# A change to a kernel

A Trainium2 kernel in raw Bass. Each change is traced through the code before it is run; then its result is given, and at the end why.

## The inputs

From the reference program:

~~~python
kernel_name = 'mk_sandwich_d1_jaxref_r4_cadaa4'
_drawn_inputs = setup_inputs
def setup_inputs(seed: int=0):
    np.random.seed(seed)
    _w = jnp.asarray
    def _L0_attn_setup():
        import math
        import jax, jax.numpy as jnp
        import numpy as np
        D_MODEL = 512
        NUM_HEADS = 16
        D_HEAD = D_MODEL // NUM_HEADS
        THETA = 10000.0
        def _rope_tables(seq_len, d_head):
            idx = jnp.arange(0, d_head, 2, dtype=jnp.float32)
            inv_freq = THETA ** (-idx / d_head)
            angles = jnp.arange(seq_len, dtype=jnp.float32)[:, None] * inv_freq[None, :]
            return (jnp.cos(angles), jnp.sin(angles))
        def _apply_rope(x, cos, sin):
            B, H, S, d = x.shape
            xp = x.reshape(B, H, S, d // 2, 2)
            xe, xo = (xp[..., 0], xp[..., 1])
            rot = jnp.stack([xe * cos - xo * sin, xe * sin + xo * cos], axis=-1)
            return rot.reshape(B, H, S, d)
        key = jax.random.key(seed)
        k_x, k_q, k_k, k_v, k_o = jax.random.split(key, 5)
        std = math.sqrt(2.0 / (D_MODEL + D_MODEL))
        x = jax.random.normal(k_x, (4, 512, D_MODEL), dtype=jnp.float32)
        Wq = jax.random.normal(k_q, (D_MODEL, D_MODEL), dtype=jnp.float32) * std
        Wk = jax.random.normal(k_k, (D_MODEL, D_MODEL), dtype=jnp.float32) * std
        Wv = jax.random.normal(k_v, (D_MODEL, D_MODEL), dtype=jnp.float32) * std
        Wo = jax.random.normal(k_o, (D_MODEL, D_MODEL), dtype=jnp.float32) * std
        return {'x': x, 'Wq': Wq, 'Wk': Wk, 'Wv': Wv, 'Wo': Wo}
    _L0_attn_in = _L0_attn_setup()
    def _L0_ffn_setup():
        import jax, jax.numpy as jnp
        import numpy as np
        E = 64
        K = 8
        D = 512
        F = 128
        FS = 128
        key = jax.random.key(seed)
        ks = jax.random.split(key, 9)
        s = 0.02
        return {'x': jax.random.normal(ks[0], (2, 256, D), jnp.float32), 'router_w': jax.random.normal(ks[1], (E, D), jnp.float32) * s, 'Wg': jax.random.normal(ks[2], (E, F, D), jnp.float32) * s, 'Wu': jax.random.normal(ks[3], (E, F, D), jnp.float32) * s, 'Wd': jax.random.normal(ks[4], (E, D, F), jnp.float32) * s, 'Wsg': jax.random.normal(ks[5], (FS, D), jnp.float32) * s, 'Wsu': jax.random.normal(ks[6], (FS, D), jnp.float32) * s, 'Wsd': jax.random.normal(ks[7], (D, FS), jnp.float32) * s, 'Wse': jax.random.normal(ks[8], (1, D), jnp.float32) * s}
    _L0_ffn_in = _L0_ffn_setup()
    _d = {'L0_attn_x': _L0_attn_in['x'], 'L0_attn_Wq': _L0_attn_in['Wq'], 'L0_attn_Wk': _L0_attn_in['Wk'], 'L0_attn_Wv': _L0_attn_in['Wv'], 'L0_attn_Wo': _L0_attn_in['Wo'], 'L0_ffn_router_w': _L0_ffn_in['router_w'], 'L0_ffn_Wg': _L0_ffn_in['Wg'], 'L0_ffn_Wu': _L0_ffn_in['Wu'], 'L0_ffn_Wd': _L0_ffn_in['Wd'], 'L0_ffn_Wsg': _L0_ffn_in['Wsg'], 'L0_ffn_Wsu': _L0_ffn_in['Wsu'], 'L0_ffn_Wsd': _L0_ffn_in['Wsd'], 'L0_ffn_Wse': _L0_ffn_in['Wse']}
    _x0 = _d['L0_attn_x']
    _d['L0_attn_x'] = jax.random.normal(jax.random.fold_in(jax.random.key(seed), 1), (4, 512, 512), dtype=_x0.dtype)
    del _x0
    return _d
def setup_inputs(seed=0):
    import zlib
    import numpy as np
    out = dict(_drawn_inputs(seed))
    spreads = {}
    factors = {}
    for name, (base, spread) in spreads.items():
        noise = np.random.default_rng([zlib.crc32(name.encode()), seed]).standard_normal(out[name].shape)
        drawn = base * np.exp(spread * noise) if base else spread * noise
        out[name] = jnp.asarray(drawn.astype(out[name].dtype))
    for name, factor in factors.items():
        out[name] = (out[name] * factor).astype(out[name].dtype)
    return out
~~~

## The kernel

This version passes the check below. Parts that the changes do not touch are left out, as marked.

~~~python
from contextlib import ExitStack
import numpy as np
import concourse.bass as bass
from concourse import mybir
FP32 = mybir.dt.float32
FP16 = mybir.dt.float16
INT32 = mybir.dt.int32
ACT = mybir.ActivationFunctionType
ALU = mybir.AluOpType
AX = mybir.AxisListType
P = 128
B, S, D = 4, 512, 512
H, DH = 16, 32
E, K, F = 64, 8, 128
THETA = 10000.0
EPS = 1e-5
TB = S // P
TILES = B * TB
DC = D // P
HG = P // DH
G = H // HG
QKV = 3 * P
UNITS = H * TB
GU = UNITS // G
GATEUP = 2 * F
MASKED = -1.0e38
SCALE = float(DH) ** -0.5
WCOLS = DC * GATEUP + D
NW = 8
XROW = D + E
HIGH = (B * S * K + E * (P - 1)) // P + 1
RING = 8
STEPS = {"proj": (0, 4, 8, 12), "qkt": (4, 8, 12, 15)}
LAST_STEPS = {"xt": (0, 2, 4, 6), "proj": (2, 5, 8, 11), "qkt": (7, 9, 12, 15)}
NORM_X_AT = (2 * GU + 13, 2 * GU + 15, 3 * GU + 1, 3 * GU + 3)
def misc_steps(g, s, last):
    if g == G - 1 and last:
        return []
    steps = STEPS if g < G - 1 else LAST_STEPS
    return [(kind, t) for t in range(TB) for kind in steps if steps[kind][t] == s]
def sandwich_kernel(nc, x, wqkv, wo, router, experts, rope, mask, headmask, ident, before, ones, upto, below,
                    steps, count, token, out):
    ctx = ExitStack()
    with ctx:
        def sb(name, shape, dtype=FP32):
            return ctx.enter_context(nc.sbuf_tensor(name, shape, dtype))
        def sem(name):
            return ctx.enter_context(nc.semaphore(name))
        x_sb = sb("x_sb", [P, TILES, D])
        attn_t = sb("attn_t", [P, TILES, G, P])
        x2_t = sb("x2_t", [P, DC, B * S])
# ... lines 52 to 65 left out
        logits = sb("logits", [P, TILES, E + 1])
        stats = sb("stats", [P, TILES, 6])
        moments = sb("moments", [P, TILES, 2])
        rstd = sb("rstd", [P, TILES])
        small = sb("small", [P, 4, 8])
        top = sb("top", [P, TILES, K])
# ... lines 72 to 85 left out
        big = sb("big", [P, NW * WCOLS])
        wqkv_sb = big[:, 0:DC * G * QKV].rearrange("p (c g n) -> p c g n", c=DC, g=G)
        x_t = big[:, 6144:8192].rearrange("p (c n) -> p c n", c=DC)
        q_pad = big[:, 8192:12288].rearrange("p (a h n) -> p a h n", a=2, h=HG)
        w_ring = big[:, :].rearrange("p (r n) -> p r n", r=NW)
        work = sb("work", [P, 5120])
# ... lines 92 to 121 left out
        y_shared = attn_t[:, :, :, :].rearrange("p t g n -> p t (g n)")
        neg_max = sb("neg_max", [P, 4])
        den = sb("den", [P, 4])
        rden = sb("rden", [P, 4])
        x2_rows = nc.dram_tensor("x2_rows", (B * S, XROW), FP32).ap()
        sum_rows = [nc.dram_tensor(f"sum_rows{p}", (B * S, D), FP32).ap() for p in range(2)]
        ps = ctx.enter_context(nc.psum_tensor("ps", [P, 8, 512], FP32))
        s_bank = [ps[:, i, :] for i in range(3)]
        pt_bank = [ps[:, 4 + i, :] for i in range(2)]
        av_bank = ps[:, 6, :]
        turn_bank = ps[:, 3, :]
        qkv_bank = ps[:, 7, :]
        NIN = 14
        s_in = [sem(f"s_in{i}") for i in range(NIN)]
        s_xin = [sem(f"s_xin{i}") for i in range(B)]
        s_moments = sem("s_moments")
        s_ln = sem("s_ln")
        s_std = sem("s_std")
        s_xn = sem("s_xn")
        s_xt_ps = sem("s_xt_ps")
        s_xt = sem("s_xt")
        s_qkv_ps = sem("s_qkv_ps")
        s_qkv = sem("s_qkv")
        s_rtmp = sem("s_rtmp")
        s_rope = sem("s_rope")
        s_qkt_ps = sem("s_qkt_ps")
        s_qkt = sem("s_qkt")
        s_scored = sem("s_scored")
        s_masked = sem("s_masked")
# ... lines 151 to 218 left out
        s_gather = [sem(f"s_gather{p}") for p in range(2)]
        s_scatter = [sem(f"s_scatter{p}") for p in range(2)]
        s_sums = [sem(f"s_sums{p}") for p in range(4)]
        block = ctx.enter_context(nc.Block())
        x_v = x.rearrange("(t p) d -> p t d", p=P)
        out_v = out.rearrange("(t p) d -> p t d", p=P)
        sums_v = [r.rearrange("(t p) d -> p t d", p=P) for r in sum_rows]
        x2_v = x2_rows.rearrange("(t p) d -> p t d", p=P)
        LOADS = [(ident_sb[:, :], ident), (rope_sb[:, :, :], rope), (hmask_sb[:, :], headmask),
                 (mask_sb[:, :], mask), (wo_sb[:, :, :], wo), (router_sb[:, :, :], router),
                 (before_sb[:, :], before), (ones_sb[:, :], ones), (upto_sb[:, :], upto), (below_sb[:, :], below),
                 (steps_sb[:, :], steps), (count_sb[:, :], count), (token_sb[:, :], token)]
        I_IDENT, I_ROPE, I_HMASK, I_MASK, I_WO, I_ROUTER, I_BEFORE, I_ONES, I_UPTO, I_BELOW, I_STEPS, I_COUNT, I_TOKEN, I_WQKV = range(14)
        def every_batch(eng, body):
            with eng.Fori(0, B - 1) as b:
                body(b, False)
            body(B - 1, True)
        def attention_roots(i):
            return i + 1 + max(i - 2, 0)
        def residual_roots(i):
            return min(i + 3, TILES) + i + 1
        @block.sync
        def _(sp):
            sp.dma_start(x_sb[:, 0:TB, :], x_v[:, 0:TB, :]).then_inc(s_xin[0], 16)
            sp.dma_start(ident_sb[:, :], ident).then_inc(s_in[I_IDENT], 16)
            sp.dma_start(wqkv_sb[:, :, :, :], wqkv).then_inc(s_in[I_WQKV], 16)
            for i in range(1, len(LOADS)):
                sp.dma_start(*LOADS[i]).then_inc(s_in[i], 16)
            for b in range(1, B):
                sp.dma_start(x_sb[:, b * TB:(b + 1) * TB, :], x_v[:, b * TB:(b + 1) * TB, :]).then_inc(s_xin[b], 16)
            sp.wait_ge(s_attn, B * G * TB)
            for r in range(NW - 1):
                sp.dma_start(w_ring[:, r, :], experts[r]).then_inc(s_wl[r], 16)
            sp.dma_start(w_ring[:, NW - 1, :], experts[E]).then_inc(s_ws, 16)
            for i in range(TILES):
                sp.wait_ge(s_x2, i + 1)
                sp.dma_start(x2_v[:, i, 0:D], xn[:, i % 2, :]).then_inc(s_x2d[i % 2], 16)
            sp.wait_ge(s_comb, 1)
            with nc.allow_non_contiguous_dma(reason="64 weights beside each row"):
                sp.dma_start(x2_v[:, :, D:XROW], prob_e).then_inc(s_combd, 16)
            sp.wait_ge(s_sdn, TILES)
            sp.dma_start(w_ring[:, NW - 1, :], experts[NW - 1]).then_inc(s_wl[NW - 1], 16)
            for r in range(NW):
                sp.wait_ge(s_wl[r], 16)
                sp.sem_inc(s_ready, 1)
            sp.wait_ge(s_tables, 4)
            with sp.Fori(0, E // NW - 1) as j:
                for r in range(NW):
                    end = sp.value_load(ends_i[0:1, bass.ts(j * NW + r, 1)], min_val=1, max_val=HIGH)
                    sp.wait_ge(s_dn, end)
                    sp.dma_start(w_ring[:, r, :], experts[j * NW + (r + NW)]).then_inc(s_wl[r], 16)
                    if r >= 2:
                        sp.wait_ge(s_wl[r - 2], (j + 2) * 16)
                        sp.sem_inc(s_ready, 1)
                for r in range(NW - 2, NW):
                    sp.wait_ge(s_wl[r], (j + 2) * 16)
                    sp.sem_inc(s_ready, 1)
            pairs = sp.value_load(pairs_i[0:1, 1:2], min_val=HIGH // 2 - TILES * 2, max_val=HIGH // 2 - 1)
            for p in range(2):
                sp.wait_ge(s_scatter[p], (pairs + (3 - p)) * 16)
            for b in range(B):
                if b >= 2:
                    sp.wait_ge(s_sum, (b - 1) * TB)
                for p in range(2):
                    sp.dma_start(sums[:, b % 2, p, :, :], sums_v[p][:, b * TB:(b + 1) * TB, :]).then_inc(s_sums[b], 16)
            for i in range(TILES):
                sp.wait_ge(s_fin, i + 1)
                sp.dma_start(out_v[:, i, :], x_sb[:, i, :]).then_inc(s_out, 16)
            sp.wait_ge(s_out, 16 * TILES)
        @block.gpsimd
        def _(pool):
            def rope_group_tile(i4, g, t):
                n = (i4 + g) * TB + t
                src = qkv[:, g % 2, t, 0:2 * P]
                pair = src.rearrange("p (h j e) -> p h j e", h=2 * HG, e=2)
                sin_pair = rope_sin[:, :].rearrange("p (h j e) -> p h j e", h=2 * HG, e=2)
                heads = src.rearrange("p (h d) -> p h d", h=2 * HG)
                cos = rope_sb[:, t, 0:DH].rearrange("p (o d) -> p o d", o=1).broadcast_to([P, 2 * HG, DH])
                nsin = rope_sb[:, t, DH:DH + 16].rearrange("p (o d) -> p o d", o=1).broadcast_to([P, 2 * HG, 16])
                psin = rope_sb[:, t, DH + 16:DH + 32].rearrange("p (o d) -> p o d", o=1).broadcast_to([P, 2 * HG, 16])
                pool.wait_ge(s_qkv, n + 1)
                pool.tensor_tensor(out=rope_cos[:, :].rearrange("p (h d) -> p h d", h=2 * HG), in0=heads,
                                   in1=cos, op=ALU.mult).then_inc(s_rtmp, 1)
                pool.tensor_tensor(out=sin_pair[:, :, :, 0], in0=pair[:, :, :, 1], in1=nsin,
                                   op=ALU.mult).then_inc(s_rtmp, 1)
                pool.tensor_tensor(out=sin_pair[:, :, :, 1], in0=pair[:, :, :, 0], in1=psin,
                                   op=ALU.mult).then_inc(s_rtmp, 1)
                pool.wait_ge(s_rtmp, (n + 1) * 3)
                pool.tensor_tensor(out=roped[:, t % 2, :], in0=rope_cos[:, :], in1=rope_sin[:, :],
                                   op=ALU.add).then_inc(s_rope, 1)
                pool.wait_ge(s_rope, n + 1)
            pool.memset(zeros, 0.0).then_inc(s_zero, 1)
            pool.wait_ge(s_in[I_ROPE], 16)
            for t in range(TB):
                rope_group_tile(0, 0, t)
            pool.wait_ge(s_zero, 1)
            for b in range(1, B):
                pool.wait_ge(s_xin[b], 16)
            for p in range(2):
                for half in range(2):
                    pool.dma_start(sums_v[p][:, 8 * half:8 * half + 8, :],
                                   zeros.rearrange("p c n -> p (c n)").rearrange("p (t n) -> p t n", n=D)).then_inc(s_scatter[p], 16)
            def batch(b, last):
                for g in range(1, G + (not last)):
                    for t in range(TB):
                        rope_group_tile(b * G, g, t)
            every_batch(pool, batch)
            for i in range(TILES):
                pool.wait_ge(s_stat, i + 1)
                pool.tensor_tensor(out=x_sb[:, i, :], in0=x_sb[:, i, :], in1=delta[:, i % 2, :],
                                   op=ALU.add).then_inc(s_x1, 1)
            for i in range(TILES):
                pool.wait_ge(s_up, i + 1)
# ... lines 332 to 335 left out
            def gather(p):
                pool.indirect_dma_start(rows[:, p, :], None, x2_rows,
                                        bass.IndirectOffsetOnAxis(ap=idx[:, p, 0:1], axis=0)).then_inc(s_gather[p], 16)
            def scatter(p):
                pool.indirect_dma_start(sum_rows[p], bass.IndirectOffsetOnAxis(ap=idx[:, p, 1:2], axis=0), y_sb[:, p, :],
                                        None, bounds_check=last_row, oob_is_err=False,
                                        compute_op=ALU.add).then_inc(s_scatter[p], 16)
            last_row = pool.to_reg(B * S - 1)
            for p in range(2):
# ... lines 345 to 366 left out
                    scatter(p)
            pool.wait_ge(s_y, pairs * 2 + 1)
            pool.sem_inc(s_issue, 1)
            scatter(0)
            for p in range(2):
                pool.wait_ge(s_gather[p], (pairs + 2) * 16)
            for i in range(TILES):
                pool.wait_ge(s_norm, i + 1)
                pool.tensor_tensor(out=x_sb[:, i, :], in0=x_sb[:, i, :], in1=y_shared[:, i, :],
                                   op=ALU.add).then_inc(s_fin, 1)
        @block.scalar
        def _(act):
            act.wait_ge(s_ln, 1)
            act.activation(rstd[:, :], moments[:, :, 1], ACT.Sqrt).then_inc(s_std, 1)
            def evac_xt(b4, t):
                act.wait_ge(s_xt_ps, b4 + t + 1)
                act.activation(x_t[:, :, bass.ts(t, P)], turn_bank.rearrange("p (c n) -> p c n", c=DC),
                               ACT.Copy).then_inc(s_xt, 1)
            def evac_qkv(i4, g, t):
                n = (i4 + g) * TB + t
                act.wait_ge(s_qkv_ps, n + 1)
                act.activation(qkv[:, g % 2, t, :], qkv_bank[:, 0:QKV], ACT.Copy).then_inc(s_qkv, 1)
            for t in range(TB):
                evac_xt(0, t)
                evac_qkv(0, 0, t)
            def exp(b, u):
                act.wait_ge(s_masked, b * UNITS + (u + 1))
                n = (u % GU // HG + 1) * P
                act.activation(probs[:, u % 4, 0:n], s_bank[u % 3][:, 0:n], ACT.Exp, bias=neg_max[:, u % 4:u % 4 + 1],
                               scale=-1.0, accum_out=den[:, u % 4:u % 4 + 1]).then_inc(s_exp, 1)
            def evac_pt(b, u):
                qt = u % GU // HG
                act.wait_ge(s_turned, b * UNITS + (u + 1))
                act.activation(probs_t[:, u % 8, 0:qt + 1, :],
                               pt_bank[u % 2].rearrange("p (k n) -> p k n", k=TB)[:, 0:qt + 1, :],
                               ACT.Copy).then_inc(s_pt, 1)
            def evac_attn(b, n):
                g, qt = divmod(n, TB)
                act.wait_ge(s_av, b * (G * TB) + (n + 1))
                act.activation(attn_t[:, b * TB + qt, g, :], av_bank[:, 0:P], ACT.Copy).then_inc(s_attn, 1)
            def batch(b, last):
                for u in range(3):
                    exp(b, u)
                for u in range(UNITS):
                    g, s = divmod(u, GU)
                    evac_pt(b, u)
                    if u + 3 < UNITS:
                        exp(b, u + 3)
                    if u % HG == 0 and u > 0:
                        evac_attn(b, u // HG - 1)
                    for kind, t in misc_steps(g, s, last):
                        if kind == "xt":
                            evac_xt((b + 1) * TB, t)
                        if kind == "proj":
                            evac_qkv(b * G, g + 1, t)
                evac_attn(b, G * TB - 1)
            every_batch(act, batch)
            for i in range(TILES + 5):
                if i < TILES:
                    act.wait_ge(s_var, attention_roots(i))
                    act.activation(small[:, i % 4, 2:3], small[:, i % 4, 1:2], ACT.Sqrt).then_inc(s_sq, 1)
                if 2 <= i < TILES + 2:
                    k = i - 2
                    act.wait_ge(s_var, residual_roots(k))
                    act.activation(small[:, k % 4, 6:7], small[:, k % 4, 5:6], ACT.Sqrt).then_inc(s_sq, 1)
                if i == 4:
                    for p in range(2):
# ... lines 434 to 463 left out
            def turned(t, p):
                need = act.value_load(weights_i[0:1, bass.ts(t, 1)], min_val=1, max_val=E)
                act.wait_ge(s_ready, need)
                act.wait_ge(s_xg_ps, t + 1)
                act.activation(rows_t[:, p, :, :], ps[:, p, :].rearrange("p (c n) -> p c n", c=DC),
                               ACT.Copy).then_inc(s_xg, 1)
            def silu(t, p):
                act.wait_ge(s_gu, t + 1)
                act.activation(gate[:, p, :], ps[:, 2 + p, 0:F], ACT.Silu).then_inc(s_gate, 1)
            turned(0, 0)
            silu(0, 0)
            turned(1, 1)
            with act.Fori(0, pairs) as j:
                for p in range(2):
                    t = j * 2 + (p + 1)
                    silu(t, (p + 1) % 2)
                    turned(t + 1, p)
            act.preload_act_table(ACT.Sqrt)
            for b in range(B):
                act.wait_ge(s_lnb, b + 1)
                act.activation(rstd[:, bass.ts(b, TB)], moments[:, bass.ts(b, TB), 1], ACT.Sqrt).then_inc(s_lnf, 1)
        @block.tensor
        def _(pe):
            def xt(b4, t, first=False):
                pe.wait_ge(s_xn, b4 + t + 1)
                if first and t > 0 or not first and t == 0:
                    pe.wait_ge(s_qkt, b4 * G + t)
                elif t > 0:
                    pe.wait_ge(s_xt, b4 + t)
                for c in range(DC):
                    mm = pe.transpose(turn_bank[:, bass.ts(c, P)], xn[:, t % 2, bass.ts(c, P)], ident_sb[:, :])
                mm.then_inc(s_xt_ps, 1)
            def proj(i4, g, t, after_xt=None):
                if after_xt is not None:
                    pe.wait_ge(s_xt, after_xt + t + 1)
                n = (i4 + g) * TB + t
                if not (isinstance(n, int) and n == 0):
                    pe.wait_ge(s_qkv, n)
                for c in range(DC):
                    mm = pe.matmul(qkv_bank[:, 0:QKV], x_t[:, c, bass.ts(t, P)], wqkv_sb[:, c, g % G, :],
                                   start=(c == 0), stop=(c == DC - 1))
                mm.then_inc(s_qkv_ps, 1)
            def qkt(i4, g, t, after_xt=None):
                n = (i4 + g) * TB + t
                pe.wait_ge(s_rope, n + 1)
                if after_xt is not None:
                    pe.wait_ge(s_xt, after_xt)
                elif not (isinstance(n, int) and n == 0):
                    pe.wait_ge(s_qkt, n)
                for c in range(2):
                    mm = pe.transpose(turn_bank[:, bass.ts(c, P)], roped[:, t % 2, bass.ts(c, P)], ident_sb[:, :])
                mm.then_inc(s_qkt_ps, 1)
            pe.wait_ge(s_in[I_IDENT], 16)
            for t in range(TB):
                xt(0, t, first=True)
                if t == 0:
                    pe.wait_ge(s_in[I_WQKV], 16)
                proj(0, 0, t, after_xt=0)
                qkt(0, 0, t, after_xt=t + 1)
            def score(b, u):
                g, (qt, h) = u // GU, divmod(u % GU, HG)
                pe.wait_ge(s_qkt, (b * G + g) * TB + (qt + 1))
                n = (qt + 1) * P
                pe.matmul(s_bank[u % 3][:, 0:n], q_pad[:, g % 2, h, bass.ts(qt, P)], k_t[:, g % 2, 0:n],
                          start=True, stop=True).then_inc(s_scored, 1)
            def turn(b, u):
                qt = u % GU // HG
                pe.wait_ge(s_probs, b * UNITS + (u + 1))
                if u >= 2:
                    pe.wait_ge(s_pt, b * UNITS + (u - 1))
                for k in range(qt + 1):
                    mm = pe.transpose(pt_bank[u % 2][:, bass.ts(k, P)], probs[:, u % 4, bass.ts(k, P)], ident_sb[:, :])
                mm.then_inc(s_turned, 1)
            def weigh(b, n):
                g, qt = divmod(n, TB)
                if n >= 1:
                    pe.wait_ge(s_attn, b * (G * TB) + n)
                pe.wait_ge(s_pt, b * UNITS + HG * (n + 1))
                for k in range(qt + 1):
                    for h in range(HG):
                        v0 = 2 * P + DH * h
                        mm = pe.matmul(av_bank[DH * h:DH * (h + 1), 0:P], qkv[:, g % 2, k, v0:v0 + DH],
                                       probs_t[:, HG * (n % 2) + h, k, :], start=(k == 0), stop=(k == qt))
                mm.then_inc(s_av, 1)
            def batch(b, last):
                for u in range(3):
                    score(b, u)
                for u in range(UNITS):
                    g, s = divmod(u, GU)
                    turn(b, u)
                    if u + 3 < UNITS:
                        score(b, u + 3)
                    if u % HG == 0 and u > 0:
                        weigh(b, u // HG - 1)
                    for kind, t in misc_steps(g, s, last):
                        if kind == "xt":
                            xt((b + 1) * TB, t)
                        if kind == "proj":
                            proj(b * G, g + 1, t, after_xt=(b + 1) * TB if g == G - 1 else None)
                        if kind == "qkt":
                            qkt(b * G, g + 1, t, after_xt=(b + 2) * TB if g == G - 1 and t == 0 else None)
                weigh(b, G * TB - 1)
            every_batch(pe, batch)
            pe.wait_ge(s_attn, B * G * TB)
            pe.wait_ge(s_in[I_WO], 16)
            pe.wait_ge(s_in[I_ROUTER], 16)
            def project(i):
                if i >= 2:
                    pe.wait_ge(s_stat, i - 1)
                for g in range(G):
                    mm = pe.matmul(ps[:, i % 2, :], attn_t[:, i, g, :], wo_sb[:, g, :], start=(g == 0), stop=(g == G - 1))
                mm.then_inc(s_y_ps, 1)
            def turn_x2(i):
                pe.wait_ge(s_x2, i + 1)
                if i >= 2:
                    pe.wait_ge(s_x2t, i - 1)
                for c in range(DC):
                    mm = pe.transpose(ps[:, 2 + i % 2, bass.ts(c, P)], xn[:, i % 2, bass.ts(c, P)], ident_sb[:, :])
                mm.then_inc(s_x2t_ps, 1)
            def route(i):
                pe.wait_ge(s_x2t, i + 1)
                if i >= 2:
                    pe.wait_ge(s_log, i - 1)
                for c in range(DC):
                    mm = pe.matmul(ps[:, 4 + i % 2, 0:E + 1], x2_t[:, c, bass.ts(i, P)], router_sb[:, c, :],
                                   start=(c == 0), stop=(c == DC - 1))
                mm.then_inc(s_log_ps, 1)
# ... lines 591 to 597 left out
            def shared_up(i):
                if i >= 2:
                    pe.wait_ge(s_up, i - 1)
                if i == 0:
                    pe.wait_ge(s_ws, 16)
                    pe.wait_ge(s_x2t, TILES)
                for c in range(DC):
                    mm = pe.matmul(ps[:, 2 + i % 2, 0:GATEUP], x2_t[:, c, bass.ts(i, P)],
                                   w_ring[:, NW - 1, c * GATEUP:(c + 1) * GATEUP], start=(c == 0), stop=(c == DC - 1))
                mm.then_inc(s_sgu, 1)
            def shared_turn(i):
                pe.wait_ge(s_shid, i + 1)
                if i >= 1:
                    pe.wait_ge(s_shte, i)
                if i == 0:
                    pe.wait_ge(s_log, TILES)
                pe.transpose(ps[:, 4, 0:P], hidden[:, i % 2, :], ident_sb[:, :]).then_inc(s_sht, 1)
            def shared_down(i):
                pe.wait_ge(s_shte, i + 1)
                if i >= 1:
                    pe.wait_ge(s_sy, i)
                pe.matmul(ps[:, 5, :], hidden_t[:, i % 2, :], w_ring[:, NW - 1, DC * GATEUP:WCOLS],
                          start=True, stop=True).then_inc(s_sdn, 1)
            tables = ps[:, 7, :]
            def count_rows():
                pe.wait_ge(s_route, 1)
                pe.matmul(tables[0:E, 0:1], earlier[:, TILES, :], ones_sb[:, 0:1], start=True, stop=True).then_inc(s_cnt_ps, 1)
            def place_rows():
                pe.wait_ge(s_cnt, 1)
                pe.matmul(tables[0:E, 8:9], upto_sb[:, :], n_col[:, 1:2], start=True, stop=True)
                pe.matmul(tables[0:1, 16:16 + E], n_col[:, 1:2], upto_sb[:, :], start=True, stop=True).then_inc(s_ends_ps, 1)
                for half in range(2):
                    o = ps[:, half, :]
                    mine = chosen[:, 8 * half:8 * half + 8, :].rearrange("p t e -> p (t e)")
                    ahead = earlier[:, 8 * half:8 * half + 8, :].rearrange("p t e -> p (t e)")
                    pe.matmul(o, before_sb[:, :], mine, start=True, stop=False)
                    pe.matmul(o, ones_sb[:, :], ahead, start=False, stop=False)
                    for k in range(8):
                        mm = pe.matmul(o[:, k * E:(k + 1) * E], n_rep, below_sb[:, :], start=False, stop=(k == 7))
                mm.then_inc(s_slots_ps, 1)
            def tile_rows():
                pe.wait_ge(s_cnt, 2)
                pe.matmul(tables[0:1, 96:96 + HIGH], ones_sb[0:E, 0:1], past_end, start=True, stop=True).then_inc(s_row_ps, 1)
            def fill_table(n):
                for m in range(n * K, (n + 1) * K):
                    pe.wait_ge(s_high, m + 1)
                    mm = pe.matmul(ps[:, 6, 0:HIGH], low_1[:, m % RING, :], high_1[:, m % RING, :],
                                   start=(m == 0), stop=(m == TILES * K - 1))
                    mm.then_inc(s_one_used, 1)
            for i in range(TILES + 1):
                if i < TILES:
                    shared_up(i)
                if i >= 1:
                    shared_turn(i - 1)
                    shared_down(i - 1)
                if i == 7:
                    count_rows()
                if i == 8:
                    place_rows()
                if i == 9:
                    tile_rows()
                if i >= 12 and i < TILES:
                    fill_table(i - 12)
            for n in range(4, TILES):
                fill_table(n)
            def turn_rows(t, p, r):
                pe.wait_ge(s_gather[p], r)
                if not isinstance(t, int) or t >= 2:
                    pe.wait_ge(s_xg, t - 1)
                for c in range(DC):
                    mm = pe.transpose(ps[:, p, bass.ts(c, P)], rows[:, p, bass.ts(c, P)], ident_sb[:, :])
                mm.then_inc(s_xg_ps, 1)
            slots_at = [pe.alloc_register(f"weights_slot{k}") for k in range(4)]
            def load_slots(j):
                pe.load(slots_at, ring_i[0:1, bass.ts(j, 1), :].rearrange("o j k -> o (j k)"))
            def slot_of(k):
                return pe.snap(slots_at[k], min_val=0, max_val=NW - 1)
            def up(t, p, slot):
                pe.wait_ge(s_xg, t + 1)
                for c in range(DC):
                    mm = pe.matmul(ps[:, 2 + p, 0:GATEUP], rows_t[:, p, c, :], w_ring[:, slot, c * GATEUP:(c + 1) * GATEUP],
                                   start=(c == 0), stop=(c == DC - 1))
                mm.then_inc(s_gu, 1)
            def turn_hidden(t, p):
                pe.wait_ge(s_hid, t + 1)
                pe.transpose(ps[:, 4, 0:P], hidden[:, p, :], ident_sb[:, :]).then_inc(s_ht_ps, 1)
            def down(t, p, slot):
                pe.wait_ge(s_ht, t + 1)
                pe.matmul(ps[:, 5 + p, :], hidden_t[:, p, :], w_ring[:, slot, DC * GATEUP:WCOLS],
                          start=True, stop=True).then_inc(s_dn, 1)
            pe.wait_ge(s_table, 1)
            pe.sem_inc(s_dn, 1)
# ... lines 690 to 697 left out
                turn_rows(j * 2 + 2, 0, (j + 2) * 16)
                down(j * 2, 0, slot_of(0))
                turn_hidden(j * 2 + 1, 1)
                up(j * 2 + 2, 0, slot_of(2))
                turn_rows(j * 2 + 3, 1, (j + 2) * 16)
                down(j * 2 + 1, 1, slot_of(1))
                turn_hidden(j * 2 + 2, 0)
                up(j * 2 + 3, 1, slot_of(3))
                load_slots(j + 1)
            down(pairs * 2, 0, slot_of(0))
        @block.vector
        def _(dve):
            for b in range(B):
                dve.wait_ge(s_xin[b], 16)
                for t in range(b * TB, (b + 1) * TB):
                    dve.bn_stats(stats[:, t, :], x_sb[:, t, :]).then_inc(s_moments, 1)
            dve.wait_ge(s_moments, TILES)
            for t in range(TILES):
                dve.bn_aggr(moments[:, t, :], stats[:, t, :]).then_inc(s_moments, 1)
            dve.wait_ge(s_moments, 2 * TILES)
            dve.tensor_scalar(moments[:, :, 1], moments[:, :, 1], EPS, None, ALU.add).then_inc(s_ln, 1)
            dve.wait_ge(s_std, 1)
            dve.reciprocal(rstd[:, :], rstd[:, :]).then_inc(s_ln, 1)
            dve.wait_ge(s_ln, 2)
            def norm_x(b4, t, first=False):
                if not (first and t < 2):
                    dve.wait_ge(s_xt_ps, b4 + t - 1)
                m = b4 + t
                dve.tensor_scalar(xn[:, t % 2, :], _row(x_sb, m),
                                  _col2(moments, m, 0), _col(rstd, m), ALU.subtract, ALU.mult).then_inc(s_xn, 1)
            def _row(t, m):
                return t[:, m, :]
            def _col(t, m):
                return t[:, bass.ts(m, 1)]
            def _col2(t, m, k):
                return t[:, m, k:k + 1]
            def take_qkt(i4, g, t):
                n = (i4 + g) * TB + t
                dve.wait_ge(s_qkt_ps, n + 1)
                dve.tensor_copy(k_t[:, g % 2, bass.ts(t, P)], turn_bank[:, P:2 * P])
                q = turn_bank[:, 0:P].rearrange("p (o n) -> p o n", o=1).broadcast_to([P, HG, P])
                hm = hmask_sb[:, :].rearrange("p (h o) -> p h o", o=1).broadcast_to([P, HG, P])
                dve.tensor_tensor(out=q_pad[:, g % 2, :, bass.ts(t, P)], in0=q, in1=hm, op=ALU.mult).then_inc(s_qkt, 1)
            dve.wait_ge(s_in[I_HMASK], 16)
            for t in range(TB):
                norm_x(0, t, first=True)
                if t >= 1:
                    take_qkt(0, 0, t - 1)
            take_qkt(0, 0, TB - 1)
            dve.wait_ge(s_in[I_MASK], 16)
            def masked(b, u):
                dve.wait_ge(s_scored, b * UNITS + (u + 1))
                dve.sem_inc(s_seen, 1)
                n = (u % GU // HG + 1) * P
                sc = s_bank[u % 3][:, 0:n]
                dve.tensor_tensor_reduce(sc, sc, mask_sb[:, S - n:S], -SCALE, 3.0e38, ALU.add, ALU.min,
                                         neg_max[:, u % 4:u % 4 + 1]).then_inc(s_masked, 1)
            def normed(b, u):
                k, n = u % 4, (u % GU // HG + 1) * P
                dve.wait_ge(s_exp, b * UNITS + (u + 1))
                dve.reciprocal(rden[:, k:k + 1], den[:, k:k + 1]).then_inc(s_recip, 1)
                dve.wait_ge(s_recip, b * UNITS + (u + 1))
                dve.tensor_scalar(probs[:, k, 0:n], probs[:, k, 0:n], rden[:, k:k + 1], None, ALU.mult).then_inc(s_probs, 1)
            def batch(b, last):
                for u in range(3):
                    masked(b, u)
                normed(b, 0)
                for u in range(UNITS):
# ... lines 766 to 768 left out
                    if u + 3 < UNITS:
                        masked(b, u + 3)
                    if u in NORM_X_AT and not last:
                        norm_x((b + 1) * TB, NORM_X_AT.index(u))
                    for kind, t in misc_steps(g, s, last):
                        if kind == "qkt":
                            take_qkt(b * G, g + 1, t)
            every_batch(dve, batch)
            dve.wait_ge(s_in[I_COUNT], 16)
            dve.tensor_copy(count_h[:, :], count_sb[:, :]).then_inc(s_own, 1)
            own = [1]
            def step(ins):
                own[0] += 1
                ins.then_inc(s_own, 1)
                dve.wait_ge(s_own, own[0])
            def mark(ins):
                own[0] += 1
                ins.then_inc(s_own, 1)
                return own[0]
            for i in range(TILES + 3):
                a, b, r, c = i, i - 1, i - 2, i - 3
                if a < TILES:
                    dve.wait_ge(s_y_ps, a + 1)
                    stats_done = mark(dve.bn_stats(stats[:, a, :], ps[:, a % 2, :]))
                if 0 <= b < TILES:
                    small_b = small[:, b % 4, :]
                    dve.wait_ge(s_sq, attention_roots(b))
                    inverse_b = mark(dve.reciprocal(small_b[:, 3:4], small_b[:, 2:3]))
                if a < TILES:
                    small_a = small[:, a % 4, :]
                    dve.wait_ge(s_own, stats_done)
                    moments_done = mark(dve.bn_aggr(small_a[:, 0:2], stats[:, a, :]))
                if 0 <= b < TILES:
                    dve.wait_ge(s_own, inverse_b)
                    dve.tensor_scalar(delta[:, b % 2, :], ps[:, b % 2, :], small_b[:, 0:1], small_b[:, 3:4],
                                      ALU.subtract, ALU.mult).then_inc(s_stat, 1)
                if a < TILES:
                    dve.wait_ge(s_own, moments_done)
                    dve.tensor_scalar(small_a[:, 1:2], small_a[:, 1:2], EPS, None, ALU.add).then_inc(s_var, 1)
                if 0 <= c < TILES:
                    small_c = small[:, c % 4, :]
                    dve.wait_ge(s_sq, residual_roots(c))
                    inverse_c = mark(dve.reciprocal(small_c[:, 7:8], small_c[:, 6:7]))
                if 0 <= r < TILES:
                    dve.wait_ge(s_x1, r + 1)
                    stats_done = mark(dve.bn_stats(stats[:, r, :], x_sb[:, r, :]))
                if 0 <= c < TILES:
                    dve.wait_ge(s_own, inverse_c)
                    if c >= 2:
                        dve.wait_ge(s_x2d[c % 2], 16 * (c // 2))
                        dve.wait_ge(s_x2t_ps, c - 1)
                    dve.tensor_scalar(xn[:, c % 2, :], x_sb[:, c, :], small_c[:, 4:5], small_c[:, 7:8],
                                      ALU.subtract, ALU.mult).then_inc(s_x2, 1)
                if 0 <= r < TILES:
                    small_r = small[:, r % 4, :]
                    dve.wait_ge(s_own, stats_done)
                    step(dve.bn_aggr(small_r[:, 4:6], stats[:, r, :]))
                    dve.tensor_scalar(small_r[:, 5:6], small_r[:, 5:6], EPS, None, ALU.add).then_inc(s_var, 1)
            dve.wait_ge(s_log, TILES)
            step(dve.tensor_reduce(rt[:, 0, :], logits[:, :, 0:E], AX.X, ALU.max))
# ... lines 829 to 831 left out
            dve.wait_ge(s_e1, TILES + 1)
            step(dve.reciprocal(rt[:, 2, :], rt[:, 1, :]))
            def per_tile(a):
                return a.rearrange("p (t o) -> p t o", o=1).broadcast_to([P, TILES, E])
# ... lines 836 to 845 left out
            for i in range(TILES):
                ins = dve.tensor_tensor(out=earlier[:, i + 1, :], in0=earlier[:, i, :], in1=chosen[:, i, :], op=ALU.add)
                if i < TILES - 1:
                    step(ins)
            ins.then_inc(s_route, 1)
            step(dve.tensor_reduce(rt[:, 3, :], top[:, :, :], AX.X, ALU.add))
            step(dve.reciprocal(rt[:, 3, :], rt[:, 3, :]))
            step(dve.tensor_tensor(out=prob_e, in0=prob_e, in1=chosen, op=ALU.mult))
# ... lines 854 to 856 left out
            dve.wait_ge(s_cnt_ps, 1)
            dve.wait_ge(s_in[I_STEPS], 16)
            dve.wait_ge(s_in[I_ONES], 16)
            dve.wait_ge(s_in[I_TOKEN], 16)
            step(dve.tensor_copy(n_col[:, 0:1], ps[0:E, 7, 0:1]))
            step(dve.tensor_scalar(n_cmp[:, :], steps_sb[:, :], n_col[:, 0:1], None, ALU.is_lt))
# ... lines 863 to 866 left out
            dve.tensor_copy(n_col[:, 2:3], ps[0:E, 7, 8:9]).then_inc(s_own, 1)
            dve.tensor_scalar(ends_i[:, :], ps[0:1, 7, 16:16 + E], 1.0, None, ALU.add).then_inc(s_tables, 1)
            own[0] += 1
            step(dve.tensor_copy(pairs_i[:, 0:1], ps[0:1, 7, 15 + E:16 + E]))
# ... lines 871 to 892 left out
            step(dve.tensor_scalar(col_i[:, :], tile_expert, float(E - 1), None, ALU.min))
            dve.tensor_scalar(weights_i[:, :], tile_expert, float(E - 1), 1.0, ALU.min, ALU.add).then_inc(s_tables, 1)
            two_by_two = col_i[:, :].rearrange("o (j k) -> o j k", k=2)
            step(dve.tensor_scalar(ring_i[:, :, 0:2], two_by_two, NW - 1, None, ALU.bitwise_and))
# ... lines 897 to 917 left out
            def stage_gather(t, p):
                dve.tensor_scalar(idx[:, p, 0:1], token_i[:, bass.ts(t, 1)], B * S - 1, None, ALU.min).then_inc(s_idx, 1)
            def expert_of(t):
                return dve.value_load(col_i[0:1, bass.ts(t, 1)], min_val=0, max_val=E - 1)
            def weight(t, p, r, col):
                dve.wait_ge(s_gather[p], r)
                dve.tensor_scalar(wcol[:, p:p + 1], rows[:, p, D:XROW][:, bass.ts(col, 1)], 1.0, None,
                                  ALU.mult).then_inc(s_weight, 1)
            def hide(t, p):
                dve.wait_ge(s_gate, t + 1)
                dve.wait_ge(s_weight, t + 1)
                dve.scalar_tensor_tensor(out=hidden[:, p, :], in0=gate[:, p, :], scalar=wcol[:, p:p + 1],
                                         in1=ps[:, 2 + p, F:GATEUP], op0=ALU.mult, op1=ALU.mult).then_inc(s_hid, 1)
            def take_y(t, p, r):
                dve.wait_ge(s_dn, t + 2)
                dve.wait_ge(s_scatter[p], r)
                dve.tensor_scalar(idx[:, p, 1:2], token_i[:, bass.ts(t, 1)], 0, None, ALU.add)
                dve.tensor_scalar(y_sb[:, p, :], ps[:, 5 + p, :], 1.0, None, ALU.mult).then_inc(s_y, 1)
            def take_hidden(t, p):
                dve.wait_ge(s_ht_ps, t + 1)
                dve.tensor_scalar(hidden_t[:, p, :], ps[:, 4, 0:P], 1.0, None, ALU.mult).then_inc(s_ht, 1)
# ... lines 939 to 957 left out
            def gather_sum(i):
                y = y_shared[:, i, :]
                b, t = divmod(i, TB)
                step(dve.scalar_tensor_tensor(out=y, in0=y, scalar=rt[:, 4, i:i + 1], in1=sums[:, b % 2, 0, t, :],
                                              op0=ALU.mult, op1=ALU.add))
                dve.tensor_tensor(out=y, in0=y, in1=sums[:, b % 2, 1, t, :], op=ALU.add).then_inc(s_sum, 1)
            def last_norm(b):
                dve.wait_ge(s_lnf, b + 1)
                step(dve.reciprocal(rstd[:, bass.ts(b, TB)], rstd[:, bass.ts(b, TB)]))
                for i in range(b * TB, (b + 1) * TB):
                    dve.tensor_scalar(y_shared[:, i, :], y_shared[:, i, :], moments[:, i, 0:1], rstd[:, i:i + 1],
                                      ALU.subtract, ALU.mult).then_inc(s_norm, 1)
            dve.wait_ge(s_sy, TILES)
            for b in range(B):
# ... lines 972 to 975 left out
                for i in range(b * TB, (b + 1) * TB):
                    dve.bn_stats(stats[:, i, :], y_shared[:, i, :]).then_inc(s_own, 1)
                own[0] += TB
                dve.wait_ge(s_own, own[0])
                for i in range(b * TB, (b + 1) * TB):
                    dve.bn_aggr(moments[:, i, :], stats[:, i, :]).then_inc(s_own, 1)
                own[0] += TB
                dve.wait_ge(s_own, own[0])
                mv = moments[:, bass.ts(b, TB), 1]
                dve.tensor_scalar(mv, mv, EPS, None, ALU.add).then_inc(s_lnb, 1)
                if b >= 1:
                    last_norm(b - 1)
# ... lines 988 to 1011 left out
def kernel(L0_attn_x, L0_attn_Wq, L0_attn_Wk, L0_attn_Wv, L0_attn_Wo, L0_ffn_router_w, L0_ffn_Wg, L0_ffn_Wu,
# ... lines 1013 to 1015 left out
    def chunks(w):
        w = np.asarray(w)
        return w.T.reshape(-1, P, w.shape[0]).transpose(1, 0, 2)
# ... lines 1019 to 1034 left out
    args = [nc.dram_tensor(n, a.shape, mybir.dt.from_np(a.dtype), kind="ExternalInput").ap() for n, a in arrays.items()]
    out = nc.dram_tensor("out", (B * S, D), FP32, kind="ExternalOutput").ap()
# ... lines 1037 to 1040 left out
~~~

## The check

Each version is built for the chip and then run in the instruction-level simulator with its race detector on. The run must end, and the outputs must be finite and agree with the reference within bounds. A version can fail by a data race, a semaphore race, a deadlock, NaN or inf, wrong values, a read of memory that it has not written, or a refusal by the build. The simulator fills memory that was never written with NaN and refuses most reads of bytes that still belong to an earlier tile. The race detector takes semaphore waits and drains, with what follows from them, as order. Queue order serves between TensorE's matmuls and transposes, except in the row-tile case below; on another engine it does not order a compute instruction's write after an earlier compute instruction's read, whatever the distance. It also counts as data races, when nothing orders them, two engines on one PSUM bank and 32-partition quadrant, reads included; two matmuls from different row tiles of one tiling mode into one bank and quadrant; and two Pool instructions in which different Q7 cores both read or both write the same 16 partitions, the cores being counted from each operand's start partition. A wait on an engine's compute instruction covers its earlier compute instructions. Most reads of SBUF or PSUM bytes last written under another tensor's name are refused, padding included.

## Change 1, to the kernel above

~~~diff
--- before.py
+++ after.py
@@ -32,6 +32,8 @@
 RING = 8
 STEPS = {"proj": (0, 4, 8, 12), "qkt": (4, 8, 12, 15)}
 LAST_STEPS = {"xt": (0, 2, 4, 6), "proj": (2, 5, 8, 11), "qkt": (7, 9, 12, 15)}
+FIRST_STEPS = [("xt", 0), ("xt", 1), ("proj", 0), ("xt", 2), ("proj", 1), ("xt", 3), ("proj", 2), ("qkt", 0),
+               ("proj", 3), ("qkt", 1), ("qkt", 2), ("qkt", 3)]
 NORM_X_AT = (2 * GU + 13, 2 * GU + 15, 3 * GU + 1, 3 * GU + 3)
 def misc_steps(g, s, last):
     if g == G - 1 and last:
@@ -131,7 +133,7 @@
         av_bank = ps[:, 6, :]
         turn_bank = ps[:, 3, :]
         qkv_bank = ps[:, 7, :]
-        NIN = 14
+        NIN = 15
         s_in = [sem(f"s_in{i}") for i in range(NIN)]
         s_xin = [sem(f"s_xin{i}") for i in range(B)]
         s_moments = sem("s_moments")
@@ -228,7 +230,8 @@
                  (mask_sb[:, :], mask), (wo_sb[:, :, :], wo), (router_sb[:, :, :], router),
                  (before_sb[:, :], before), (ones_sb[:, :], ones), (upto_sb[:, :], upto), (below_sb[:, :], below),
                  (steps_sb[:, :], steps), (count_sb[:, :], count), (token_sb[:, :], token)]
-        I_IDENT, I_ROPE, I_HMASK, I_MASK, I_WO, I_ROUTER, I_BEFORE, I_ONES, I_UPTO, I_BELOW, I_STEPS, I_COUNT, I_TOKEN, I_WQKV = range(14)
+        I_IDENT, I_ROPE, I_HMASK, I_MASK, I_WO, I_ROUTER, I_BEFORE, I_ONES, I_UPTO, I_BELOW, I_STEPS, I_COUNT, I_TOKEN, I_WQKV,\
+            I_WQKV0 = range(NIN)
         def every_batch(eng, body):
             with eng.Fori(0, B - 1) as b:
                 body(b, False)
@@ -241,11 +244,14 @@
         def _(sp):
             sp.dma_start(x_sb[:, 0:TB, :], x_v[:, 0:TB, :]).then_inc(s_xin[0], 16)
             sp.dma_start(ident_sb[:, :], ident).then_inc(s_in[I_IDENT], 16)
-            sp.dma_start(wqkv_sb[:, :, :, :], wqkv).then_inc(s_in[I_WQKV], 16)
-            for i in range(1, len(LOADS)):
+            sp.dma_start(wqkv_sb[:, :, 0, :], wqkv[:, :, 0, :]).then_inc(s_in[I_WQKV0], 16)
+            for i in (I_ROPE, I_HMASK, I_MASK):
                 sp.dma_start(*LOADS[i]).then_inc(s_in[i], 16)
+            sp.dma_start(wqkv_sb[:, :, 1:G, :], wqkv[:, :, 1:G, :]).then_inc(s_in[I_WQKV], 16)
             for b in range(1, B):
                 sp.dma_start(x_sb[:, b * TB:(b + 1) * TB, :], x_v[:, b * TB:(b + 1) * TB, :]).then_inc(s_xin[b], 16)
+            for i in range(I_WO, len(LOADS)):
+                sp.dma_start(*LOADS[i]).then_inc(s_in[i], 16)
             sp.wait_ge(s_attn, B * G * TB)
             for r in range(NW - 1):
                 sp.dma_start(w_ring[:, r, :], experts[r]).then_inc(s_wl[r], 16)
@@ -310,6 +316,8 @@
             pool.memset(zeros, 0.0).then_inc(s_zero, 1)
             pool.wait_ge(s_in[I_ROPE], 16)
             for t in range(TB):
+                if t >= 2:
+                    pool.wait_ge(s_qkt_ps, t - 1)
                 rope_group_tile(0, 0, t)
             pool.wait_ge(s_zero, 1)
             for b in range(1, B):
@@ -376,8 +384,11 @@
                                    op=ALU.add).then_inc(s_fin, 1)
         @block.scalar
         def _(act):
-            act.wait_ge(s_ln, 1)
-            act.activation(rstd[:, :], moments[:, :, 1], ACT.Sqrt).then_inc(s_std, 1)
+            def root(first, last, k):
+                act.wait_ge(s_ln, k)
+                act.activation(rstd[:, first * TB:last * TB], moments[:, first * TB:last * TB, 1],
+                               ACT.Sqrt).then_inc(s_std, 1)
+            root(0, 1, 1)
             def evac_xt(b4, t):
                 act.wait_ge(s_xt_ps, b4 + t + 1)
                 act.activation(x_t[:, :, bass.ts(t, P)], turn_bank.rearrange("p (c n) -> p c n", c=DC),
@@ -386,9 +397,12 @@
                 n = (i4 + g) * TB + t
                 act.wait_ge(s_qkv_ps, n + 1)
                 act.activation(qkv[:, g % 2, t, :], qkv_bank[:, 0:QKV], ACT.Copy).then_inc(s_qkv, 1)
-            for t in range(TB):
-                evac_xt(0, t)
-                evac_qkv(0, 0, t)
+            for kind, t in FIRST_STEPS:
+                if kind == "xt":
+                    evac_xt(0, t)
+                if kind == "proj":
+                    evac_qkv(0, 0, t)
+            root(1, B, 3)
             def exp(b, u):
                 act.wait_ge(s_masked, b * UNITS + (u + 1))
                 n = (u % GU // HG + 1) * P
@@ -484,10 +498,10 @@
                 act.activation(rstd[:, bass.ts(b, TB)], moments[:, bass.ts(b, TB), 1], ACT.Sqrt).then_inc(s_lnf, 1)
         @block.tensor
         def _(pe):
-            def xt(b4, t, first=False):
+            def xt(b4, t):
                 pe.wait_ge(s_xn, b4 + t + 1)
-                if first and t > 0 or not first and t == 0:
-                    pe.wait_ge(s_qkt, b4 * G + t)
+                if t == 0 and not isinstance(b4, int):
+                    pe.wait_ge(s_qkt, b4 * G)
                 elif t > 0:
                     pe.wait_ge(s_xt, b4 + t)
                 for c in range(DC):
@@ -514,12 +528,16 @@
                     mm = pe.transpose(turn_bank[:, bass.ts(c, P)], roped[:, t % 2, bass.ts(c, P)], ident_sb[:, :])
                 mm.then_inc(s_qkt_ps, 1)
             pe.wait_ge(s_in[I_IDENT], 16)
-            for t in range(TB):
-                xt(0, t, first=True)
-                if t == 0:
-                    pe.wait_ge(s_in[I_WQKV], 16)
-                proj(0, 0, t, after_xt=0)
-                qkt(0, 0, t, after_xt=t + 1)
+            for kind, t in FIRST_STEPS:
+                if kind == "xt":
+                    xt(0, t)
+                if kind == "proj":
+                    if t == 0:
+                        pe.wait_ge(s_in[I_WQKV0], 16)
+                    proj(0, 0, t, after_xt=0)
+                if kind == "qkt":
+                    qkt(0, 0, t, after_xt=TB if t == 0 else None)
+            pe.wait_ge(s_in[I_WQKV], 16)
             def score(b, u):
                 g, (qt, h) = u // GU, divmod(u % GU, HG)
                 pe.wait_ge(s_qkt, (b * G + g) * TB + (qt + 1))
@@ -647,18 +665,19 @@
             for i in range(TILES + 1):
                 if i < TILES:
                     shared_up(i)
+                if i == 6:
+                    place_rows()
                 if i >= 1:
                     shared_turn(i - 1)
+                if i == 6:
+                    tile_rows()
+                if i >= 1:
                     shared_down(i - 1)
-                if i == 7:
+                if i == 5:
                     count_rows()
-                if i == 8:
-                    place_rows()
-                if i == 9:
-                    tile_rows()
-                if i >= 12 and i < TILES:
-                    fill_table(i - 12)
-            for n in range(4, TILES):
+                if i >= 8 and i < TILES:
+                    fill_table(i - 8)
+            for n in range(8, TILES):
                 fill_table(n)
             def turn_rows(t, p, r):
                 pe.wait_ge(s_gather[p], r)
@@ -707,18 +726,23 @@
             down(pairs * 2, 0, slot_of(0))
         @block.vector
         def _(dve):
-            for b in range(B):
-                dve.wait_ge(s_xin[b], 16)
-                for t in range(b * TB, (b + 1) * TB):
-                    dve.bn_stats(stats[:, t, :], x_sb[:, t, :]).then_inc(s_moments, 1)
-            dve.wait_ge(s_moments, TILES)
-            for t in range(TILES):
-                dve.bn_aggr(moments[:, t, :], stats[:, t, :]).then_inc(s_moments, 1)
-            dve.wait_ge(s_moments, 2 * TILES)
-            dve.tensor_scalar(moments[:, :, 1], moments[:, :, 1], EPS, None, ALU.add).then_inc(s_ln, 1)
-            dve.wait_ge(s_std, 1)
-            dve.reciprocal(rstd[:, :], rstd[:, :]).then_inc(s_ln, 1)
-            dve.wait_ge(s_ln, 2)
+            def moments_of_input(first, last):
+                done, n, k = 2 * first * TB, (last - first) * TB, 2 * min(first, 1)
+                for b in range(first, last):
+                    dve.wait_ge(s_xin[b], 16)
+                    for t in range(b * TB, (b + 1) * TB):
+                        dve.bn_stats(stats[:, t, :], x_sb[:, t, :]).then_inc(s_moments, 1)
+                dve.wait_ge(s_moments, done + n)
+                for t in range(first * TB, last * TB):
+                    dve.bn_aggr(moments[:, t, :], stats[:, t, :]).then_inc(s_moments, 1)
+                dve.wait_ge(s_moments, done + 2 * n)
+                variances = moments[:, first * TB:last * TB, 1]
+                dve.tensor_scalar(variances, variances, EPS, None, ALU.add).then_inc(s_ln, 1)
+                dve.wait_ge(s_std, k // 2 + 1)
+                roots = rstd[:, first * TB:last * TB]
+                dve.reciprocal(roots, roots).then_inc(s_ln, 1)
+                dve.wait_ge(s_ln, k + 2)
+            moments_of_input(0, 1)
             def norm_x(b4, t, first=False):
                 if not (first and t < 2):
                     dve.wait_ge(s_xt_ps, b4 + t - 1)
@@ -741,9 +765,9 @@
             dve.wait_ge(s_in[I_HMASK], 16)
             for t in range(TB):
                 norm_x(0, t, first=True)
-                if t >= 1:
-                    take_qkt(0, 0, t - 1)
-            take_qkt(0, 0, TB - 1)
+            for t in range(TB):
+                take_qkt(0, 0, t)
+            moments_of_input(1, B)
             dve.wait_ge(s_in[I_MASK], 16)
             def masked(b, u):
                 dve.wait_ge(s_scored, b * UNITS + (u + 1))
~~~

### Trace

1. The hunks, in the order of the diff.
 - Adds `FIRST_STEPS`, twelve (kind, t) pairs.
 - `NIN` goes from 14 to 15, and a name `I_WQKV0` is added.
 - SP: the `wqkv` load is split into group 0 (`s_in[14]`) and groups 1..3 (`s_in[13]`). Loads 4..12 move behind the x loads.
 - Pool prologue: new waits on `s_qkt_ps` for t >= 2.
 - ACT: `root` is called twice; the evacuations follow `FIRST_STEPS`.
 - PE: the waits of `xt` change, the prologue is reordered (banks 3 and 7), and a WQKV wait is added.
 - PE shared loop: `count_rows` moves to i=5, `place_rows` and `tile_rows` to i=6, `fill_table` starts at i=8 (banks 0, 1, 6, 7).
 - DVE: `moments_of_input` is called for batch 0, then for batches 1..3. `take_qkt` moves behind all four `norm_x`.

2. Names and loads. The tuple lists 14 old names plus one, so `range(15)` fits. `LOADS` has 13 entries: index 0 is issued alone, 1..3 in the first loop, 4..12 in the second, so every one is still issued. `wqkv_sb` occupies 4*4*384 = 6144 columns of `big`. Slice `[:, :, 0, :]` is four runs of 384 fp32, and `[:, :, 1:G, :]` is four runs of 1152; both have a contiguous last dim. The source was copied whole into a four-dimensional destination, and the new subscripts assume the same four dims. The host array is made in omitted lines.

3. Does PE read weights before they land? Prologue `proj` uses `g % G` = 0 after `pe.wait_ge(s_in[I_WQKV0], 16)`. Groups 1..3 are read first inside `batch`, behind `pe.wait_ge(s_in[I_WQKV], 16)`. Each semaphore has one DMA of 16, and the Trainium skill's DMA page says that the full 16 means that all data has landed. Covered.

4. Late loads. Do readers lose an order they had through `s_xin`? `wo` and `router` have their own PE waits. DVE waits for COUNT, STEPS, ONES and TOKEN. Any PE waits for BEFORE, ONES, UPTO and BELOW lie in omitted lines. The expert loads are still issued after all of these, and `shared_up(0)` waits on `s_ws` ahead of `count_rows`, so the reorder does not alter their place relative to that point.

5. Bank 3 in the prologue, run by hand. PE runs xt0, xt1, proj0, xt2, proj1, xt3, proj2, qkt0, proj3, qkt1, qkt2, qkt3. xt0 has an integer b4, so it takes neither wait. xt1 waits `s_xt >= 1`, xt2 >= 2, xt3 >= 3: ACT has read bank 3 each time. qkt0 has `after_xt=TB`, so `s_xt >= 4`. qkt1..3 wait `s_qkt >= 1, 2, 3`, when DVE has finished both of its reads. Inside the loop, `xt((b+1) * TB, 0)` has a register b4 and waits `s_qkt >= 16(b+1)`, the old value. The last batch issues no `xt`. No two engines meet in bank 3.

6. Bank 7 and `x_t`. proj t waits `s_xt >= t+1` and, for t >= 1, `s_qkv >= t`. proj0 writes the bank first. The old evacuation is over before each overwrite.

7. Could the prologue lock up? ACT runs xt0, xt1, qkv0, xt2, qkv1, xt3, qkv2, qkv3, in step with PE. DVE does norms 0 and 1 freely; norm 2 needs `s_xt_ps >= 1` and norm 3 needs 2, and these come from xt0 and xt1. Then `take_qkt` 0 needs qkt0, which needs rope 0, which needs qkv0. Rope 2 needs `s_qkt_ps >= 1` (qkt0) and `s_qkv >= 3`; rope 3 needs `s_qkt_ps >= 2`. qkt1 needs rope 1 and `s_qkt >= 1`, both independent of ropes 2 and 3. The chain reaches qkt3.

8. `roped` has two slots, and all projections now run ahead of most of the turns. Would rope 2 overwrite slot 0 under qkt0? The added `pool.wait_ge(s_qkt_ps, t - 1)` gives 1 for t=2 and 2 for t=3, exactly the readers of those slots. Batch 0's rope (g=1, t=0) waits `s_qkv >= 5`; its projection comes after qkt3 on PE, and matmuls complete in program order by the skill's TensorE page. `rope_cos` and `rope_sin` are guarded by `s_rope >= n+1`.

9. `xn`: norm 2 overwrites slot 0 after xt0 completes, norm 3 slot 1 after xt1. Batch 1's first norm waits `s_xt_ps >= 3`, which covers xt2 on slot 0; its second waits 4, covering xt3.

10. Moments. Call (0,1): done=0, n=4, k=0; `s_moments` waits 4 and 8, `s_ln` goes to 1, `s_std` 1, `s_ln` 2. Call (1,4): done=8, n=12, k=2; waits 20 and 32, `s_ln` 3, `s_std` 2, `s_ln` 4. ACT's `root(1, B, 3)` waits `s_ln >= 3`, which only the second epsilon add reaches. The two calls touch columns 0..3 and 4..15 of `rstd`, `moments` and `stats`, which are disjoint. `norm_x` for batch 1 comes after the wait for `s_ln >= 4`. ACT reaches the second root after evac_qkv 3, on which DVE's last `take_qkt` relies, so there is no cycle. Each in-place step has a wait before it.

11. Routing tables: do the earlier positions lose an order? `count_rows` keeps `s_route`, `place_rows` keeps `s_cnt >= 1`, `tile_rows` keeps `s_cnt >= 2`. Banks 0 and 1 were last used by `project`, read by DVE before it reached `s_route`. Bank 7 is read by DVE at column 0 before the second table write. The exact increment that gives `s_cnt` = 2 is omitted; the wait itself did not change. Shared work uses banks 2 to 5.

12. Could the earlier stops lock up? At i=5 PE stands on `s_route` after shared_up(5) and shared_down(4). DVE needs `s_log` = 16, produced before `shared_turn(0)` can pass, and `s_e1` = 17. Where ACT issues its exponentials among the shared evacuations is omitted; a lock would need one placed behind shared work of index 6 or 7. At i=6, `place_rows` and `tile_rows` need only DVE's table arithmetic in the printed lines.

13. `fill_table`: n = 0..7 at i = 8..15, then `range(8, TILES)`: all 16, in order, so m runs 0..127 with one start and one stop on bank 6. `tile_rows` still precedes it. The producers of `s_high` are omitted; under the old order they were already complete enough to feed PE from i=12, in mid loop, so they are not gated on the loop's end.

14. Weighing. No printed buffer or bank loses its guard. The riskiest new access is Pool rewriting `roped`, closed by `pool.wait_ge(s_qkt_ps, t - 1)`. What remains is a possible lock at `count_rows` or `fill_table` through omitted ACT or DVE lines, with nothing printed that shows one. The forecast is a pass.

Verdict before the run: it passes the check (chance of passing: 83 in 100).

### Result

The version passed the check.

## Why change 1 passed

A near version failed with a data race:

~~~text
RaceCondition: Single-core race (core 0)
WRITE(work) without proper synchronization with prior op READ(work) which is PE instruction #29, but this WRITE is only synchronized with PE instructions through #28.
Prior Instruction I-2339 :  PE Matmult wait:S[s_xt]>=4 out=[dt.float32@ps_set+1536:[[4096, 128], [1, 128]]] in=[dt.float32@ident_sb_set:[[128, 128], [1, 128]], dt.float32@work_set+3072:[[5120, 128], [1, 128]]] start_tensor_calc=True stop_tensor_calc=True is_transpose=True tile_size=(128, 128) tile_position=(0, 0) 
[cut]
~~~

From that version to this one:

~~~diff
--- before.py
+++ after.py
@@ -317,4 +317,6 @@
             pool.wait_ge(s_in[I_ROPE], 16)
             for t in range(TB):
+                if t >= 2:
+                    pool.wait_ge(s_qkt_ps, t - 1)
                 rope_group_tile(0, 0, t)
             pool.wait_ge(s_zero, 1)
~~~

The place that could most easily have broken is the two-slot `roped` buffer, `roped[:, t % 2, :]`. In `FIRST_STEPS` all four projections except the last precede `qkt` 0, so `s_qkv` no longer holds Pool back: `s_qkv >= 3`, which releases rope 2, can be met before PE has issued the transposes of slot 0. In the passing kernel before the change, `qkt(0, 0, t)` stood before the later `xt` and `proj` on PE, so `s_qkv >= 3` already implied that qkt 0 was complete.

The line `pool.wait_ge(s_qkt_ps, t - 1)` restores this: 1 before rope 2, 2 before rope 3, the reader of the same slot each time.

The near version lacks just those two lines. Its message names a WRITE to `work` against a PE read, a transpose with `S[s_xt]>=4`, output at `ps_set+1536` (bank 3, column 0) and input at `work_set+3072`. In the printed prologue that is qkt 0's first transpose, which waits `after_xt=TB`; the writer is cut, and is likely rope 2's final add. The rule comes from the checker: a write after another engine's read needs a wait that covers the read.

The trace in hindsight. Step 8 decided it: it named the `roped` slots, the missing order and the line that closes it, which the near version's message confirms. Step 12 is too narrow in one clause: at `count_rows` in i=5, `shared_turn(5)` and `shared_down(5)` are not yet issued either, so a lock could also come from an exponential placed behind that work of index 5, not only behind index 6 or 7. The counts hold: `s_moments` 4, 8, 20, 32; `s_ln` 1 to 4; `fill_table` 0..7 at i = 8..15, then 8..15.

Steps 11 to 13 rested partly on left-out lines (the `s_cnt`, `s_high` and `s_e1` producers), and step 2 on the unprinted shape of `wqkv`. The pass settles these for the simulator: the lock feared at `count_rows` or `fill_table` did not occur. Behaviour on a chip was not run.

To carry over. When producer steps are moved ahead of the consumers of a two-slot buffer, check whether the old issue order supplied the write-after-read order, and look for a new wait on the consumer's completion for every reused slot.
